# A change to a kernel

A Trainium2 kernel in raw Bass. Each change is traced through the code before it is run; then its result is given, and at the end why.

## The inputs

From the reference program:

~~~python
kernel_name = 'mk_perceiver_d1_seqx_r8_d2a0ea'
~~~

The reference program's inputs, by name, type and shape:

~~~text
x: float32 [128, 32, 128]
ctx_768: float32 [128, 257, 96]
L0_xattn_Wq: float32 [128, 1024]
L0_xattn_Wk: float32 [96, 1024]
L0_xattn_Wv: float32 [96, 1024]
L0_xattn_Wo: float32 [1024, 128]
L0_xattn_bo: float32 [128]
L0_attn_mix_k: float32 [1, 1, 128]
L0_attn_mix_v: float32 [1, 1, 128]
L0_attn_mix_r: float32 [1, 1, 128]
L0_attn_W_key: float32 [128, 128]
L0_attn_W_value: float32 [128, 128]
L0_attn_W_receptance: float32 [128, 128]
L0_attn_W_output: float32 [128, 128]
L0_attn_time_decay: float32 [16]
L0_attn_time_first: float32 [16]
L0_ffn_Wr: float32 [8, 128]
L0_ffn_br: float32 [8]
L0_ffn_W1: float32 [8, 512, 128]
L0_ffn_b1: float32 [8, 512]
L0_ffn_W2: float32 [8, 128, 512]
L0_ffn_b2: float32 [8, 128]
~~~

## The kernel

This version passes the check below. Parts that the changes do not touch are left out, as marked.

~~~python
from contextlib import ExitStack
import concourse.bass as bass
from concourse import mybir
ALU = mybir.AluOpType
ACT = mybir.ActivationFunctionType
AX = mybir.AxisListType
F32 = mybir.dt.float32
F16 = mybir.dt.float16
I32 = mybir.dt.int32
U32 = mybir.dt.uint32
P = 128
EPS = 1e-5
FMAX = 3.4028234663852886e38
def wait(eng, sem, value):
    if isinstance(value, int) and value <= 0:
        return
    eng.wait_ge(sem, value)
class Chain:
    def __init__(self, eng, sem):
        self.eng, self.sem, self.base, self.count = eng, sem, 0, 0
    def at(self, base):
        self.base, self.count = base, 0
    def link(self, ins):
        self.count += 1
        ins.then_inc(self.sem, 1)
        self.eng.wait_ge(self.sem, self.base + self.count)
    def mark(self, ins):
        self.count += 1
        ins.then_inc(self.sem, 1)
def perceiver_layer_kernel(nc, x, ctx, ctxT, WqT, WkT, WvT, Wo, bo, mixT, W4T, WrT, br, W1T, b1T_d, W2T, b2, out):
    B, N, C = x.shape
    _, M, CC = ctx.shape
    HD = WqT.shape[0]
    H = 16
    D = HD // H
    SCALE = float(D) ** -0.5
    TOK = B * N
    G = TOK // P
    GB = P // N
    QT = H * N // P
    Q = H * N
    MC = M // P
    LAST = M - 1
    assert M == MC * P + 1 and Q == 512
    NP2 = 2
    CH = 8
    CT = G // CH
    SEQ = CT * GB
    T = CT * P
    E = WrT.shape[1]
    FF = W1T.shape[2]
    FC = FF // P
    HS = C // H
    R3 = 3
    MG = 2
    MS = MG * GB
    MT = MG * P
    MCH = G // MG
    LR = R3 * QT
    RW = C + 3
    NT = G + E
    UN = 4
    PK = 8
    NK = NT // PK
    FAR = 1 << 20
    top = ExitStack()
    def sb(name, shape, dt=F32):
        return top.enter_context(nc.sbuf_tensor(name, shape, dt))
    def sem(name):
        return top.enter_context(nc.semaphore(name))
    with top:
        quad = top.enter_context(nc.psum_tensor("quad", [P, 4, 512], F32))
        bank = [quad[:, i, :] for i in range(4)]
        bank += [top.enter_context(nc.psum_tensor(f"bank{i}", [P, 512], F32)) for i in range(4, 8)]
        R = sb("R", [P, G, RW])
        X = R[:, :, 0:C]
# ... lines 77 to 94 left out
        NQ = 4
        GQ = G // NQ
# ... lines 97 to 155 left out
        s_pad = sem("s_pad")
        s_ctx = [sem(f"s_ctx{i}") for i in range(NP2)]
        s_ctxT = [sem(f"s_ctxT{i}") for i in range(NP2)]
        s_chi = sem("s_chi")
        s_clo = sem("s_clo")
        s_c256 = sem("s_c256")
        s_ch = sem("s_ch")
# ... lines 163 to 170 left out
        s_nmax = sem("s_nmax")
        s_exp = sem("s_exp")
        s_Ph = sem("s_Ph")
        s_Pl = sem("s_Pl")
        s_Pm = sem("s_Pm")
        s_go = sem("s_go")
        s_PT = [sem(f"s_PT{i}") for i in range(NP2)]
        s_hl = sem("s_hl")
        s_hm = sem("s_hm")
        s_PV = sem("s_PV")
        s_rec = sem("s_rec")
# ... lines 182 to 201 left out
        s_row = sem("s_row")
        s_hot = sem("s_hot")
        s_cnt = sem("s_cnt")
        s_pos = sem("s_pos")
        s_te = sem("s_te")
        s_sorted = sem("s_sorted")
        s_route = sem("s_route")
        s_f = {n: sem("f_" + n) for n in ("xn", "xT", "xc", "lg", "rt")}
        s_xs = [sem(f"s_xs{u}") for u in range(4)]
        s_store = [sem(f"s_store{u}") for u in range(4)]
        s_t = {n: sem("t_" + n) for n in ("xn", "xT", "xh", "xl", "h", "hr", "hh", "hl", "y", "yb", "out")}
        block = top.enter_context(nc.Block())
        arena = ExitStack()
        def asb(name, shape, dt=F32):
            return arena.enter_context(nc.sbuf_tensor(name, shape, dt))
        x1h = asb("x1h", [P, TOK], F16)
        x1l = asb("x1l", [P, TOK], F16)
        bob = asb("bob", [P, C])
        Ahi = asb("Ahi", [P, H, CC], F16)
        Alo = asb("Alo", [P, H, CC], F16)
        Bhi = asb("Bhi", [CC, H, C], F16)
        Blo = asb("Blo", [CC, H, C], F16)
        raw = asb("raw", [P, NP2, GB, MC, CC])
        NC8 = NP2 * GB
        CW = CC + 1
        CS = CC + 2
        chi = asb("chi", [P, NC8, MC, CS], F16)
        clo = asb("clo", [P, NC8, MC, CS], F16)
        c256 = asb("c256", [P, CC])
        c256h = asb("c256h", [P, CS], F16)
        c256l = asb("c256l", [P, CS], F16)
        MP = M + 1
        rawT = asb("rawT", [CC, NP2, GB, MP])
        Z = asb("Z", [R3, B, CS], F16)
        cT = asb("cT", [CC, 4, 2, MP], F16)
        qh = asb("qh", [CC, NP2, GB, Q], F16)
        ql = asb("ql", [CC, NP2, GB, Q], F16)
        nmax = asb("nmax", [P, NP2, QT])
        rsum = asb("rsum", [P, NP2, QT])
        Pe = asb("Pe", [P, NP2, 2, MP])
        MK = MC * P
        PHL = asb("PHL", [P, NP2, QT * (2 * MK + P)], F16)
        Pmain = PHL[:, :, 0:QT * 2 * MK].rearrange("p n (t l k) -> p n t l k", t=QT, l=2)
        Plast = PHL[:, :, QT * 2 * MK:].rearrange("p n (t i) -> p n t i", t=QT)
        PT = asb("PT", [P, NP2, QT * (2 * MC + 1), P], F16)
        On = asb("On", [P, NP2, QT, CC])
        Ohl = asb("Ohl", [P, NP2, 2, QT, P], F16)
        warena = ExitStack()
        wqT = warena.enter_context(nc.sbuf_tensor("wqT", [P, H // 2, P], F32))
        wkT = warena.enter_context(nc.sbuf_tensor("wkT", [P, H // 2, CC], F32))
        wvT = warena.enter_context(nc.sbuf_tensor("wvT", [P, H // 2, CC], F32))
        wo_r = warena.enter_context(nc.sbuf_tensor("wo_r", [P, H // 2, C], F32))
        warena.close()
        OT = asb("OT", [P, NP2, 2 * QT, GB, P], F16)
        arena.close()
        late = ExitStack()
        def lsb(name, shape, dt=F32):
            return late.enter_context(nc.sbuf_tensor(name, shape, dt))
        w1r = lsb("w1r", [P, E, FF])
        w2fr = lsb("w2fr", [P, E, FF])
        W1h = lsb("W1h", [P, E, FF], F16)
        W1l = lsb("W1l", [P, E, FF], F16)
        W2h = lsb("W2h", [P, E, FF], F16)
        W2l = lsb("W2l", [P, E, FF], F16)
        wrT = lsb("wrT", [P, E])
        brb = lsb("brb", [P, E])
        b1T = lsb("b1T", [P, E * FC])
        b2b = lsb("b2b", [P, E, C + 1])
        desc = lsb("desc", [P, E])
        tri = lsb("tri", [P, P], F16)
        onesh = lsb("onesh", [P, P], F16)
        onesr = lsb("onesr", [P, G])
        kk = lsb("kk", [P, E, G])
        ti = lsb("ti", [P, NT, E])
        fill = lsb("fill", [P, RW])
        x3T = lsb("x3T", [P, 2, T])
        lg = lsb("lg", [P, G, E])
        eq = lsb("eq", [P, G, E])
        wt = lsb("wt", [P, G, E])
# ... lines 281 to 284 left out
        before = lsb("before", [P, G, E])
        slot = lsb("slot", [P, G, E])
        gt = lsb("gt", [P, E, G])
        tiles = lsb("tiles", [P, E])
        ends = lsb("ends", [P, E])
        offs = lsb("offs", [P, E])
        ge = lsb("ge", [P, NT, E])
        te = lsb("te", [P, NT])
        tep = lsb("tep", [P, NT])
        pkf = lsb("pkf", [P, NK])
        pk = lsb("pk", [P, NK], I32)
        posf = lsb("posf", [P, G])
        pos = lsb("pos", [P, G], U32)
        xs = lsb("xs", [P, UN, RW])
        xsn = lsb("xsn", [P, 2, C])
        xsh = lsb("xsh", [P, 2, P], F16)
        xsl = lsb("xsl", [P, 2, P], F16)
        hr = lsb("hr", [P, 2, FC, P])
        hh = lsb("hh", [P, UN, FC, P], F16)
        hl = lsb("hl", [P, UN, FC, P], F16)
        yb = lsb("yb", [P, UN, C + 1])
        yout = lsb("yout", [P, UN, C])
        idx = lsb("idx", [P, UN], U32)
        late.close()
        bankh = [b[:, :].bitcast(F16) for b in bank]
        zdram = nc.dram_tensor("last_rows", [R3, B, CS], F16, kind="Internal").ap()
        ORDER = (2, 3, 0, 1)
        xt_dram = x.rearrange("(g b) n c -> (b n) g c", b=GB)
        out_rows = out.rearrange("b n c -> (b n) c")
        sorted_rows = nc.dram_tensor("sorted_rows", [NT * P, RW], F32, kind="Internal").ap()
        ctx_main = ctx[:, 0:MC * P, :].rearrange("b (p s) c -> p b s c", s=MC)
        def heads(buf, k):
            return buf[:, :, :].rearrange("p (q two) c -> p two q c", two=2)[:, k % 2, 4 * (k // 2):4 * (k // 2) + 4, :]
        def where(it, j):
            return 8 * it + j, 2 * it + j // GB, j % GB, (j // GB) % NP2
        def pe_scores(n, par, b, s4):
            wait(nc.tensor, s_cTh, n + 1)
            wait(nc.tensor, s_cT, n + 1)
            for k, t in enumerate(ORDER):
                if t >= 2:
                    wait(nc.tensor, s_exp, QT * (n - 1) + k + 1)
                elif t == 0:
                    wait(nc.tensor, s_Pl, n)
                for i, (w, c) in enumerate(((qh, 0), (qh, 1), (ql, 0))):
                    last = nc.tensor.matmul(bank[t][:, 0:MP], w[:, par, b, t * P:(t + 1) * P],
                                            cT[:, s4, c, 0:MP], start=(i == 0), stop=(i == 2))
                last.then_inc(s_S, 1)
        QB = (0, 1, 2, 3)
        def pe_q(k, c, tok, b=4, free=None):
            wait(nc.tensor, s_ql, k if free is None else free)
            for hh in range(QT):
                h = QT * c + hh
                for k, (w, a) in enumerate(((Ahi, x1h), (Ahi, x1l), (Alo, x1h))):
                    last = nc.tensor.matmul(bank[b][0:CC, hh * P:(hh + 1) * P], w[:, h, :], a[:, tok],
                                            start=(k == 0), stop=(k == 2))
            last.then_inc(s_q, 1)
        O5 = bank[5][:, 0:QT * CW].rearrange("p (t c) -> p t c", c=CW)
        def pe_pv(n, par, s8, turns):
            wait(nc.tensor, s_PT[par], 16 * turns)
            if n_static(n) == 0:
                wait(nc.tensor, s_pad, 6)
                wait(nc.tensor, s_z, 16)
            wait(nc.tensor, s_On, n)
            for t in range(QT):
                for k, (hl, w) in enumerate(((0, chi), (0, clo), (1, chi))):
                    for c in range(MC):
                        nc.tensor.matmul(O5[:, t, :], PT[:, par, (2 * t + hl) * MC + c, :], w[:, s8, c, 0:CW],
                                         start=(k == 0 and c == 0), stop=False)
                z = Z[:, bass.ds(n, 1), 0:CW].rearrange("p o c -> p (o c)")
                last = nc.tensor.matmul(O5[:, t, :], PT[0:R3, par, QT * 2 * MC + t, :], z, start=False, stop=True)
            last.then_inc(s_PV, 1)
        def pe_y(n, part, gp, turns):
            if part == 0:
                for b in range(GB):
                    wait(nc.tensor, s_OT[GB * gp + b], 16 * turns)
                wait(nc.tensor, s_res, turns * 2 - 2 + gp)
            if n_static(n) == 6:
                wait(nc.tensor, s_abl, 8)
            for h in range(part * QT, part * QT + QT):
                for k, (hl, w) in enumerate(((0, Bhi), (0, Blo), (1, Bhi))):
                    o = OT[0:CC, gp, hl * QT + h // QT, :, :].rearrange("p b r -> p (b r)")[:, h % QT:GB * P:QT]
                    last = nc.tensor.matmul(bank[7][:, 0:C], o, w[:, h, :],
                                            start=(h == 0 and k == 0), stop=(h == H - 1 and k == 2))
            last.then_inc(s_y, 1)
        def n_static(n):
            return n if isinstance(n, int) else None
        def exists(n, last=B):
            return not isinstance(n, int) or 0 <= n < last
        def mixed(it, j):
            return (it, j - 1) if j >= 0 else (it - 1, 6)
        def pe_step(it, j):
            n, g, jj, gp = where(it, j)
            if exists(n + 1):
                if (j + 1) % GB == 0:
                    wait(nc.tensor, s_ql, n + 5)
                pe_scores(n + 1, ((j + 1) // GB) % NP2, (j + 1) % GB, (j + 1) % 4)
            if exists(n - 1):
                pe_pv(n - 1, (j - 1) % NP2, (j - 1) % NC8, 4 * it + (j - 1) // 2 + 1)
            if exists(n + 5):
                pe_q(n + 5, (j + 1) % GB, bass.ds(P * (g + 1 + (jj + 1) // GB), P))
# ... lines 385 to 390 left out
        def chunk(it, back):
            c = it - back
            return c if exists(c, MCH) else None
        UNIT = {4: 1, 6: 2, 8: 3, 10: 4, 12: 5, 14: 6, 15: 7}
        def pe_early(n):
            n = n_static(n)
            if n is not None and -1 <= n < 3:
# ... lines 398 to 400 left out
                for a in range(4):
                    lo, pair = (k % 2) * D, k // 2 * 4 + a
                    last = nc.tensor.matmul(bank[6][0:CC, a * C:(a + 1) * C], wvT[lo:lo + D, pair, :],
                                            wo_r[lo:lo + D, pair, :], start=True, stop=True)
                last.then_inc(s_ab, 1)
            if n in UNIT:
# ... lines 407 to 410 left out
        def act_early(n):
# ... lines 412 to 419 left out
            if n == 5:
                wait(nc.scalar, s_w2, 32)
                nc.scalar.activation(nlw[:, :], dcy, ACT.Exp).then_inc(s_texp, 1)
                wait(nc.scalar, s_m["zero"], 5)
            if n == 7:
                wait(nc.scalar, s_tdve, 2)
                wait(nc.scalar, s_tab, 1)
                nc.scalar.activation(apw[:, :], tt[:, :], ACT.Exp, scale=nlw2[:, 0:1]).then_inc(s_texp, 1)
        def act_x1h(u):
            wait(nc.scalar, s_x1T, u + 1)
            nc.scalar.activation(x1h[:, T * u:T * (u + 1)], bank[6 if u else 3][:, :], ACT.Copy).then_inc(s_x1h, 1)
        def dve_x1l(u):
            wait(nc.vector, s_x1h, u + 1)
            nc.vector.tensor_tensor(x1l[:, T * u:T * (u + 1)], bank[6 if u else 3][:, :], x1h[:, T * u:T * (u + 1)],
                                    ALU.subtract).then_inc(s_x1l, 1)
        def dve_moments1(groups):
            for k in groups:
                if k % GQ == 0:
                    nc.vector.wait_ge(s_x[k // GQ], 16)
                nc.vector.bn_stats(stats[:, k, :], X[:, k, :]).then_inc(s_ln, 1)
            for k in groups:
                nc.vector.wait_ge(s_ln, k + 1)
                nc.vector.bn_aggr(mv1[:, k, :], stats[:, k, :]).then_inc(s_mv1, 1)
        def dve_norm1(u):
            wait(nc.vector, s_x1T, u - 1)
            wait(nc.vector, s_rst1, u // 2 + 1)
            for t in range(CT):
                k = CT * u + t
                last = nc.vector.tensor_scalar(xn[:, u % 2, t, :], X[:, k, :], mv1[:, k, 0:1], rst1[:, k:k + 1],
                                               ALU.subtract, ALU.mult)
            last.then_inc(s_xn1, 1)
        def dve_early(n):
# ... lines 452 to 475 left out
        def dve_early_end(n):
            n = n_static(n)
            if n is not None and -1 <= n < 3:
                k = n + 1
                wait(nc.vector, s_abh, 5 + k)
                nc.vector.tensor_tensor(heads(Blo, k), bank[6][0:CC, :].rearrange("p (a c) -> p a c", a=4),
                                        heads(Bhi, k), ALU.subtract).then_inc(s_abl, 1)
            if n in UNIT:
                dve_x1l(UNIT[n])
# ... lines 485 to 502 left out
        def pool_bo(u):
            wait(nc.gpsimd, s_bob, 16)
            wait(nc.gpsimd, s_xn1, u + 1)
            xc = X[:, CT * u:CT * (u + 1), :]
            nc.gpsimd.tensor_tensor(xc, xc, bob[:, :].unsqueeze(1).broadcast_to([P, CT, C]), ALU.add).then_inc(s_bo, 1)
        def pool_early(n):
            n = n_static(n)
            if n in (2, 6, 10):
                pool_rstd1({2: 1, 6: 2, 10: 3}[n])
            if n in UNIT:
                pool_bo(UNIT[n])
            if n == 3:
                pool_tables()
# ... lines 516 to 542 left out
        def pe_mix(it, j, n):
# ... lines 544 to 552 left out
                last.then_inc(s_m["xT"], 1)
            if j == 0 and chunk(it, 2) is not None:
                if n_static(it) == 2:
                    wait(nc.tensor, s_m["w"], 2)
                    wait(nc.tensor, s_tab, 5)
                    wait(nc.tensor, s_w2, 32)
                nc.tensor.matmul(bank[6][:, 0:MT], wka[:, :], xT33[:, :, 1:N + 1], start=True, stop=False)
                nc.tensor.matmul(bank[6][:, 0:MT], wkb[:, :], xT33[:, :, 0:N], start=False, stop=True)\
                    .then_inc(s_m["k"], 1)
            if j == 5 and chunk(it, 3) is not None:
                c = it - 3
                wait(nc.tensor, s_m["o"], c + 1)
                for t in range(MG):
                    last = nc.tensor.matmul(bank[6][:, t * P:(t + 1) * P], oT[:, t * P:(t + 1) * P],
                                            w2T[:, 3, :], start=True, stop=True)
                last.then_inc(s_m["y"], 1)
            if j == 1 and chunk(it, 2) is not None:
                nc.tensor.matmul(bank[6][:, 0:MT], blk[:, :], ek[:, :], start=True, stop=True).then_inc(s_m["sum"], 1)
            if j == 2 and chunk(it, 2) is not None:
                wait(nc.tensor, s_m["xm"], it - 1)
                nc.tensor.matmul(bank[6][:, 0:MT], w2T[:, 1, :], xm[:, 0, :], start=True, stop=True).then_inc(s_m["v"], 1)
            if j == 3 and chunk(it, 2) is not None:
                nc.tensor.matmul(bank[6][:, 0:MT], w2T[:, 2, :], xm[:, 1, :], start=True, stop=True).then_inc(s_m["r"], 1)
        def n_par(j):
            return j % NP2
        def act_step(it, j):
            n, g, jj, gp = where(it, j)
            if exists(n + 4):
                par, first = ((j + 4) // GB) % NP2, (j + 4) % GB == 0
                turns = it + 1 + ((j + 4) // GB - ((j + 4) // GB) % NP2) // NP2
                if first:
                    wait(nc.scalar, s_ctx[par], 16 * turns)
                act_chi(n + 4, (j + 4) % NC8, par, (j + 4) % GB)
                if first:
                    wait(nc.scalar, s_ctxT[par], 16 * turns)
                act_cT(n + 4, (j + 4) % 4, par, (j + 4) % GB)
            if exists(n + 1):
                p = n_par(j + 1)
                for k, t in enumerate(ORDER):
                    if k == 0:
                        wait(nc.scalar, s_Pm, n)
                    if k % 2 == 0:
                        wait(nc.scalar, s_nmax, 2 * (n + 1) + k // 2 + 1)
                    dst = Pe[:, p, t - 2, :] if t >= 2 else bank[t][:, 0:MP]
                    nc.scalar.activation(dst, bank[t][:, 0:MP], ACT.Exp, bias=nmax[:, p, t:t + 1]).then_inc(s_exp, 1)
                    if k == 1:
                        wait(nc.scalar, s_PT[p], 16 * (4 * it + (j + 1) // 2))
                    if k % 2:
                        src = Pe[:, p, :, 0:MK] if t >= 2 else quad[:, 0:2, 0:MK]
                        wait(nc.scalar, s_exp, QT * (n + 1) + k + 1)
                        nc.scalar.activation(Pmain[:, p, t - 1:t + 1, 0, :], src, ACT.Copy).then_inc(s_Ph, 1)
            if exists(n + 5):
                act_q(n + 5, (gp + 1 + (jj + 1) // GB) % NP2, (j + 1) % GB)
            if exists(n - 1):
                p = n_par(j - 1)
                wait(nc.scalar, s_OT[(j - 3) % 8], 16 * (it + (j - 3) // 8 + 1))
                wait(nc.scalar, s_On, n)
                nc.scalar.activation(Ohl[:, p, 0, :, 0:CC], On[:, p, :, :], ACT.Copy).then_inc(s_Oh, 1)
            act_mix(*mixed(it, j))
            act_early(n)
        def act_chi(n, s8, par, b):
            wait(nc.scalar, s_PV, n - 7)
            nc.scalar.activation(chi[:, s8, :, 0:CC], raw[:, par, b, :, :], ACT.Copy).then_inc(s_chi, 1)
        def act_cT(n, s4, par, b):
            wait(nc.scalar, s_S, QT * (n - 3))
            nc.scalar.activation(cT[:, s4, 0, :], rawT[:, par, b, :], ACT.Copy).then_inc(s_cTh, 1)
        def act_mix(it, j):
            if j == -1 and chunk(it, 2) is not None:
                c = it - 2
                wait(nc.scalar, s_m["k"], c)
                wait(nc.scalar, s_m["xm"], c)
                wait(nc.scalar, s_m["xT"], c + 1)
                nc.scalar.activation(xT33[:, :, 1:N + 1], time(bank[6][:, 0:MT]), ACT.Copy).then_inc(s_m["xc"], 1)
            if j == 0 and chunk(it, 2) is not None:
                c = it - 2
                wait(nc.scalar, s_m["ekv"], c)
                wait(nc.scalar, s_m["k"], c + 1)
                nc.scalar.activation(ek[:, :], bank[6][:, 0:MT], ACT.Exp).then_inc(s_m["ek"], 1)
            if j == 1 and chunk(it, 2) is not None:
                c = it - 2
                wait(nc.scalar, s_m["dn"], c)
                wait(nc.scalar, s_m["fab"], 2 * c)
                wait(nc.scalar, s_m["sum"], c + 1)
                nc.scalar.activation(esum[:, :], bank[6][:, 0:MT], ACT.Copy).then_inc(s_m["esum"], 1)
            if j == 3 and chunk(it, 2) is not None:
                c = it - 2
                wait(nc.scalar, s_m["er1"], c)
                wait(nc.scalar, s_m["r"], c + 1)
                nc.scalar.activation(er[:, :], bank[6][:, 0:MT], ACT.Exp, scale=-1.0).then_inc(s_m["er"], 1)
                wait(nc.scalar, s_m["dm"], c)
                wait(nc.scalar, s_m["er"], c + 1)
                nc.scalar.activation(er1[:, :], er[:, :], ACT.Copy, bias=1.0).then_inc(s_m["er1"], 1)
        def q_view(buf, par, c):
            return buf[:, par, :, c * P:(c + 1) * P].rearrange("p b (t h) -> p h b t", h=QT)
        def act_q(k, par, c, b=4):
            wait(nc.scalar, s_q, k + 1)
            wait(nc.scalar, s_S, QT * (k - c) - QT * GB)
            nc.scalar.activation(q_view(qh, par, c), bank[b][0:CC, :].rearrange("p (h b t) -> p h b t", h=QT, b=GB),
                                 ACT.Copy).then_inc(s_qh, 1)
        def dve_q(k, par, c, b=4):
            wait(nc.vector, s_qh, k + 1)
            nc.vector.tensor_tensor(q_view(ql, par, c), bank[b][0:CC, :].rearrange("p (h b t) -> p h b t", h=QT, b=GB),
                                    q_view(qh, par, c), ALU.subtract).then_inc(s_ql, 1)
        def dve_max(n, p, pair):
            wait(nc.vector, s_S, QT * n + 2 * pair + 2)
            t = ORDER[2 * pair]
            nc.vector.tensor_reduce(nmax[:, p, t:t + 2], quad[:, t:t + 2, 0:M], AX.X, ALU.max, negate=True)\
                .then_inc(s_nmax, 1)
        def dve_step(it, j):
            n, g, jj, gp = where(it, j)
            if exists(n + 1):
                dve_max(n + 1, n_par(j + 1), 0)
            dve_stat_waits(it, j, g, jj)
            if exists(n + 1):
                dve_max(n + 1, n_par(j + 1), 1)
            dve_stat(it, j, g, jj, gp)
            dve_mix_a(*mixed(it, j))
            if jj == 2 and exists(g - 2, G):
                wait(nc.vector, s_m["stat"], g - 1)
            if exists(n - 1):
                p = n_par(j - 1)
                wait(nc.vector, s_Oh, n - 2)
                wait(nc.vector, s_Ol, n - 2)
                wait(nc.vector, s_PV, n)
                nc.vector.reciprocal(rsum[:, p, :], O5[:, :, CC]).then_inc(s_rec, 1)
                wait(nc.vector, s_rec, n)
                nc.vector.tensor_tensor(On[:, p, :, :], O5[:, :, 0:CC], rsum[:, p, :].unsqueeze(2).broadcast_to([P, QT, CC]),
                                        ALU.mult).then_inc(s_On, 1)
            if exists(n + 1):
                p = n_par(j + 1)
                wait(nc.vector, s_Ph, 2 * (n + 1) + 2)
                nc.vector.tensor_copy(Plast[:, p, 0:2, 0:2], quad[:, 0:2, MK:MP]).then_inc(s_hl, 1)
                nc.vector.tensor_tensor(Pmain[:, p, 0:2, 1, :], quad[:, 0:2, 0:MK], Pmain[:, p, 0:2, 0, :], ALU.subtract)
                wait(nc.vector, s_hl, n + 2)
                nc.vector.tensor_tensor(Plast[:, p, 0:2, 2:3], quad[:, 0:2, MK:M], Plast[:, p, 0:2, 0:1],
                                        ALU.subtract).then_inc(s_Pl, 1)
            dve_mix_b(*mixed(it, j))
            if exists(n + 5):
                dve_q(n + 5, (gp + 1 + (jj + 1) // GB) % NP2, (j + 1) % GB)
            if jj == 2 and exists(g - 2, G):
                nc.vector.bn_aggr(mv[:, gp, :], stats2[:, gp, :]).then_inc(s_m["mv"], 1)
            dve_early(n)
            dve_mix_c(*mixed(it, j))
            if jj == 1 and exists(g - 2, G):
                wait(nc.vector, s_y, n - 5)
                tile = X[:, bass.ds(g - 2, 1), :].rearrange("p o c -> p (o c)")
                nc.vector.tensor_tensor(tile, tile, bank[7][:, 0:C], ALU.add).then_inc(s_res, 1)
            dve_mix_end(*mixed(it, j))
            dve_early_end(n)
        def dve_stat_waits(it, j, g, jj):
            if jj == 2 and exists(g - 2, G):
                wait(nc.vector, s_m["mv"], g - 3)
                wait(nc.vector, s_m["xd"], it - 1)
                wait(nc.vector, s_res, g - 1)
            it, j = mixed(it, j)
            if j == 6 and chunk(it, 3) is not None:
                wait(nc.vector, s_m["res"], it - 2)
        def dve_stat(it, j, g, jj, gp):
            if jj == 2 and exists(g - 2, G):
                nc.vector.bn_stats(stats2[:, gp, :],
                                   X[:, bass.ds(g - 2, 1), :].rearrange("p o c -> p (o c)")).then_inc(s_m["stat"], 1)
            it, j = mixed(it, j)
            if j == 6 and chunk(it, 3) is not None:
                c = it - 3
                for t in range(MG):
                    nc.vector.bn_stats(stats[:, bass.ds(MG * c + t, 1), :].rearrange("p o s -> p (o s)"),
                                       X[:, bass.ds(MG * c + t, 1), :].rearrange("p o c -> p (o c)")).then_inc(s_m["stat3"], 1)
        def dve_scans(c, k, half):
            wait(nc.vector, s_m["st"], 2 * c - 1 + k)
            wait(nc.vector, s_m["fab"], 2 * c + 1 + k)
            for b in range(half * MS // 2, (half + 1) * MS // 2):
                last = nc.vector.tensor_tensor_scan(cs[:, 1 - k, b, 1:N + 1], onesn[:, :],
                                                    fab[:, 1 - k, b * N:(b + 1) * N], 0.0, ALU.mult, ALU.add)
            last.then_inc(s_m["cs"], 1)
        def dve_state(c, k):
            wait(nc.vector, s_m["sst"], 2 * c)
            wait(nc.vector, s_m["st"], 2 * c + 1 + k)
            nc.vector.tensor_scalar(scl[:, 1 - k, :], sraw[:, 1 - k, :], -FMAX, FMAX, ALU.max, ALU.min)\
                .then_inc(s_m["scl"], 1)
            wait(nc.vector, s_m["scl"], 2 * c + 1 + k)
            nc.vector.scalar_tensor_tensor(sst[:, 1 - k, :], sraw[:, 1 - k, :], FMAX, scl[:, 1 - k, :],
                                           ALU.is_le, ALU.mult).then_inc(s_m["sst"], 1)
        def dve_mix_a(it, j):
            if j in (3, 4) and chunk(it, 2) is not None:
                dve_scans(it - 2, j - 3, 0)
            if j in (5, 6) and chunk(it, 2) is not None:
                dve_state(it - 2, j - 5)
            if j == -1 and chunk(it, 3) is not None:
                c = it - 3
                wait(nc.vector, s_m["dm"], c)
                wait(nc.vector, s_m["esum"], c + 1)
                wait(nc.vector, s_m["sst"], 2 * c + 1)
                nc.vector.scalar_tensor_tensor(den[:, :], esum[:, :], nlw[:, 1:2], sst[:, 1, :], ALU.mult, ALU.add)\
                    .then_inc(s_m["dn"], 1)
        def dve_mix_b(it, j):
            if j in (3, 4) and chunk(it, 2) is not None:
                dve_scans(it - 2, j - 3, 1)
            if j == -1 and chunk(it, 3) is not None:
                c = it - 3
                wait(nc.vector, s_m["o"], c)
                wait(nc.vector, s_m["sst"], 2 * c + 2)
                nc.vector.scalar_tensor_tensor(num[:, :], ekv[:, :], nlw[:, 1:2], sst[:, 0, :], ALU.mult, ALU.add)\
                    .then_inc(s_m["num"], 1)
                wait(nc.vector, s_m["rec"], c)
                wait(nc.vector, s_m["er1"], c + 1)
                wait(nc.vector, s_m["dn"], c + 1)
                nc.vector.scalar_tensor_tensor(denm[:, :], den[:, :], 1e-6, er1[:, :], ALU.max, ALU.mult)\
                    .then_inc(s_m["dm"], 1)
        def dve_mix_c(it, j):
            if j == 0 and chunk(it, 3) is not None:
                c = it - 3
                wait(nc.vector, s_m["o"], c)
                wait(nc.vector, s_m["dm"], c + 1)
                nc.vector.reciprocal(rec[:, :], denm[:, :]).then_inc(s_m["rec"], 1)
        def dve_mix_end(it, j):
            if j == 5 and chunk(it, 3) is not None:
                c = it - 3
                wait(nc.vector, s_m["y"], c + 1)
                xc = X[:, bass.ds(MG * c, MG), :]
                nc.vector.tensor_tensor(xc, xc, bank[6][:, 0:MT].rearrange("p (t c) -> p t c", t=MG), ALU.add)\
                    .then_inc(s_m["res"], 1)
            if j == 2 and chunk(it, 2) is not None:
                c = it - 2
                wait(nc.vector, s_m["fab"], 2 * c)
                wait(nc.vector, s_m["num"], c)
                wait(nc.vector, s_m["ek"], c + 1)
                wait(nc.vector, s_m["v"], c + 1)
                nc.vector.tensor_tensor(ekv[:, :], ek[:, :], bank[6][:, 0:MT], ALU.mult).then_inc(s_m["ekv"], 1)
        def pool_clo(n, s8, par, b):
            wait(nc.gpsimd, s_chi, n + 1)
            nc.gpsimd.tensor_tensor(clo[:, s8, :, 0:CC], raw[:, par, b, :, :], chi[:, s8, :, 0:CC], ALU.subtract)\
                .then_inc(s_clo, 1)
        def pool_cT(n, s4, par, b):
            wait(nc.gpsimd, s_cTh, n + 1)
            nc.gpsimd.tensor_tensor(cT[:, s4, 1, :], rawT[:, par, b, :], cT[:, s4, 0, :], ALU.subtract)\
                .then_inc(s_cT, 1)
        def pool_step(it, j):
            n, g, jj, gp = where(it, j)
            if exists(n + 4):
                pool_clo(n + 4, (j + 4) % NC8, ((j + 4) // GB) % NP2, (j + 4) % GB)
                pool_cT(n + 4, (j + 4) % 4, ((j + 4) // GB) % NP2, (j + 4) % GB)
            if exists(n + 1):
                p = n_par(j + 1)
                wait(nc.gpsimd, s_Ph, 2 * (n + 1) + 1)
                nc.gpsimd.tensor_tensor(Pmain[:, p, 2:4, 1, :], Pe[:, p, :, 0:MK], Pmain[:, p, 2:4, 0, :], ALU.subtract)
                nc.gpsimd.tensor_copy(Plast[:, p, 2:4, 0:2], Pe[:, p, :, MK:MP]).then_inc(s_hm, 1)
                wait(nc.gpsimd, s_hm, n + 2)
                nc.gpsimd.tensor_tensor(Plast[:, p, 2:4, 2:3], Pe[:, p, :, MK:M], Plast[:, p, 2:4, 0:1],
                                        ALU.subtract).then_inc(s_Pm, 1)
            if exists(n - 1):
                p = n_par(j - 1)
                wait(nc.gpsimd, s_Oh, n)
                nc.gpsimd.tensor_tensor(Ohl[:, p, 1, :, 0:CC], On[:, p, :, :], Ohl[:, p, 0, :, 0:CC], ALU.subtract)\
                    .then_inc(s_Ol, 1)
            pool_mix(*mixed(it, j))
            pool_early(n)
        def pool_mix(it, j):
            if j == 5 and chunk(it, 1) is not None:
                c = it - 1
                r = 6 * c
                wait(nc.gpsimd, s_m["mv"], MG * (c + 1))
                wait(nc.gpsimd, s_m["xn"], c)
                nc.gpsimd.tensor_tensor(vep[:, :], mv[:, :, 1], consts[:, 0, 0:MG], ALU.add).then_inc(s_m["rs"], 1)
                wait(nc.gpsimd, s_m["rs"], r + 1)
                nc.gpsimd.tensor_tensor(rs0[:, :], vep[:, :], consts[:, 1, 0:MG], ALU.pow).then_inc(s_m["rs"], 1)
                nc.gpsimd.tensor_tensor(rsv[:, :], vep[:, :], consts[:, 1, 0:MG], ALU.mult).then_inc(s_m["rs"], 1)
                wait(nc.gpsimd, s_m["rs"], r + 3)
                nc.gpsimd.tensor_tensor(rsq[:, :], rs0[:, :], rs0[:, :], ALU.mult).then_inc(s_m["rs"], 1)
                wait(nc.gpsimd, s_m["rs"], r + 4)
                nc.gpsimd.tensor_tensor(rsv[:, :], rsq[:, :], rsv[:, :], ALU.mult).then_inc(s_m["rs"], 1)
                wait(nc.gpsimd, s_m["rs"], r + 5)
                nc.gpsimd.tensor_tensor(rsc[:, :], rsv[:, :], consts[:, 2, 0:MG], ALU.add).then_inc(s_m["rs"], 1)
                wait(nc.gpsimd, s_m["rs"], r + 6)
                wait(nc.gpsimd, s_m["xT"], c)
                nc.gpsimd.tensor_tensor(rst2[:, :], rs0[:, :], rsc[:, :], ALU.mult).then_inc(s_m["rs2"], 1)
            if j == 6 and chunk(it, 1) is not None:
                c = it - 1
                nc.gpsimd.tensor_tensor(xd[:, :, :], X[:, bass.ds(MG * c, MG), :],
                                        mv[:, :, 0:1].broadcast_to([P, MG, C]), ALU.subtract).then_inc(s_m["xd"], 1)
                wait(nc.gpsimd, s_m["rs2"], c + 1)
                wait(nc.gpsimd, s_m["xd"], c + 1)
                nc.gpsimd.tensor_tensor(xn2[:, :, :], xd[:, :, :], rst2[:, :].unsqueeze(2).broadcast_to([P, MG, C]),
                                        ALU.mult).then_inc(s_m["xn"], 1)
            if j == -1 and chunk(it, 2) is not None:
                c = it - 2
                wait(nc.gpsimd, s_m["xc"], c + 1)
                nc.gpsimd.tensor_tensor(time(dx[:, :]), xT33[:, :, 1:N + 1], xT33[:, :, 0:N], ALU.subtract)\
                    .then_inc(s_m["dx"], 1)
            if j == 0 and chunk(it, 3) is not None:
# ... lines 842 to 874 left out
        LIT = B // 8
        def pipeline(eng, step):
            for i in range(5):
                for j in range(-1, 7):
                    step(i, j)
            with eng.Fori(5, LIT - 1) as it:
                for j in range(-1, 7):
                    step(it, j)
            for j in range(-1, 7):
                step(LIT - 1, j)
            for j in range(-1, 6):
                step(LIT, j)
        def drain_mix(step):
            step(LIT, 6)
            for i in (LIT + 1, LIT + 2):
                for j in range(-1, 7):
                    step(i, j)
            step(LIT + 3, -1)
        def time(a):
            return a.rearrange("p (s n) -> p s n", n=N)
        def over_seqs(a):
            return a.unsqueeze(1).broadcast_to([P, MS, N])
        def over_tiles(eng, step, routed=True):
            packs, experts = {}, {}
            def expert(s):
                q, digit = divmod(s, PK)
                if q not in packs:
                    packs[q] = eng.value_load(pk[0:1, q:q + 1], min_val=0, max_val=E ** PK - 1)
                if s not in experts:
                    experts[s] = (packs[q] // E ** digit) % E
                return experts[s]
            for it in range(NT // UN + 2):
                for u in range(1 - UN, 1):
                    step(it, u, lambda v: expert(UN * it + v))
        def dve_var(chain):
            chain.mark(nc.vector.tensor_tensor(tmpv[:, :], stats[:, :, 1], stats[:, :, 4], ALU.add))
            chain.mark(nc.vector.tensor_tensor(std[:, :], stats[:, :, 1], stats[:, :, 4], ALU.subtract))
            chain.link(nc.vector.tensor_tensor(rst[:, :], stats[:, :, 2], stats[:, :, 5], ALU.add))
            chain.mark(nc.vector.tensor_scalar(mean[:, :], tmpv[:, :], 0.5, None, ALU.mult))
            chain.link(nc.vector.scalar_tensor_tensor(varp[:, :], std[:, :], 0.25, std[:, :], ALU.mult, ALU.mult))
            chain.link(nc.vector.tensor_scalar(tmpv[:, :], rst[:, :], 1.0 / C, EPS, ALU.mult, ALU.add))
        def dve_rstd(chain):
            nc.vector.tensor_tensor(varp[:, :], varp[:, :], tmpv[:, :], ALU.add).then_inc(s_var, 1)
            nc.vector.wait_ge(s_var, 1)
            nc.vector.wait_ge(s_std, 1)
            chain.link(nc.vector.reciprocal(rst[:, :], std[:, :]))
            chain.link(nc.vector.tensor_tensor(tmpv[:, :], rst[:, :], rst[:, :], ALU.mult))
            chain.link(nc.vector.tensor_tensor(tmpv[:, :], tmpv[:, :], varp[:, :], ALU.mult))
            chain.link(nc.vector.tensor_scalar(tmpv[:, :], tmpv[:, :], -0.5, 1.5, ALU.mult, ALU.add))
            chain.link(nc.vector.tensor_tensor(rst[:, :], rst[:, :], tmpv[:, :], ALU.mult))
        def act_std():
            nc.scalar.wait_ge(s_var, 1)
            nc.scalar.activation(std[:, :], varp[:, :], ACT.Sqrt).then_inc(s_std, 1)
        def dve_norm(i, par, s):
            for t in range(CT):
                k = CT * i + t
                last = nc.vector.tensor_scalar(xn[:, par, t, :], X[:, bass.ds(k, 1), :].rearrange("p o c -> p (o c)"),
                                               mean[:, bass.ds(k, 1)],
                                               rst[:, bass.ds(k, 1)], ALU.subtract, ALU.mult)
            last.then_inc(s, 1)
        def pe_norm_T(par, b, s):
            for t in range(CT):
                last = nc.tensor.transpose(bank[b][:, t * P:(t + 1) * P], xn[:, par, t, :], identf[:, :])
            last.then_inc(s, 1)
        @block.sync
        def _(sp):
            GX = G // NQ
            def load_x(i):
                sp.dma_start(X[:, GX * i:GX * (i + 1), :], xt_dram[:, GX * i:GX * (i + 1), :]).then_inc(s_x[i], 16)
            def load_ctx(g, par):
                b0 = GB * g
                wait(sp, s_clo, GB * (g - 1))
                wait(sp, s_cT, GB * (g - 1))
                sp.dma_start(rawT[:, par, :, :], ctxT[bass.ds(b0, GB), :, :].rearrange("b c m -> c b m"))\
                    .then_inc(s_ctxT[par], 16)
                sp.dma_start(raw[:, par, :, 0:MC, :], ctx_main[:, bass.ds(b0, GB), :, :]).then_inc(s_ctx[par], 16)
# ... lines 951 to 969 left out
            def sp_step(it, j):
                n, g, jj, gp = where(it, j)
                ns = n_static(n)
                if exists(n):
                    p = n_par(j)
                    wait(sp, s_PV, n - 1)
                    sp.sem_inc(s_go)
                    wait(sp, s_Pl, n + 1)
                    sp.sem_inc(s_go)
                    wait(sp, s_Pm, n + 1)
                    if ns == 0:
                        sp.wait_ge(s_pad, 6)
# ... lines 982 to 985 left out
                if exists(n - 2):
# ... lines 987 to 992 left out
                    sp.sem_inc(s_go)
                    sp.dma_start(OT[:, (j - 2) // GB % NP2, :, (j - 2) % GB, :], Ohl[:, n_par(j - 2), :, :, :], transpose=True)\
                        .then_inc(s_OT[(j - 2) % 8], 16)
            pipeline(sp, sp_step)
# ... lines 997 to 1009 left out
            def load_tile(s, u):
                wait(sp, s_t["xn"], s - UN + 1)
                wait(sp, s_t["yb"], s - UN + 1)
                sp.dma_start(xs[:, u, :], sorted_rows[bass.ds(P * s, P), :]).then_inc(s_xs[u], 16)
# ... lines 1014 to 1021 left out
        def _(pool):
# ... lines 1023 to 1038 left out
            pool.wait_ge(s_ch, 1)
            nc.gpsimd.tensor_tensor(c256l[:, 0:CC], c256[:, :], c256h[:, 0:CC], ALU.subtract).then_inc(s_ch, 1)
            nc.gpsimd.memset(chi[:, :, :, CC:CS], 1.0).then_inc(s_pad, 1)
            nc.gpsimd.memset(clo[:, :, :, CC:CS], 0.0).then_inc(s_pad, 1)
            nc.gpsimd.memset(Plast[:, :, :, R3:P], 0.0).then_inc(s_pad, 1)
            nc.gpsimd.memset(Ohl[:, :, :, :, CC:P], 0.0).then_inc(s_pad, 1)
            for b in range(GB - 1):
# ... lines 1046 to 1097 left out
        def _(act):
# ... lines 1099 to 1117 left out
            for k in range(2 * E):
                dst, src = ((W1h, w1r), (W2h, w2fr))[k % 2]
                act.wait_ge(s_w3r[k // 4], 32)
                nc.scalar.activation(dst[:, k // 2, :], src[:, k // 2, :], ACT.Copy).then_inc(s_w3h, 1)
            act.wait_ge(s_te, 1)
            act.wait_ge(s_f["lg"], CH)
            def act_tile(it, u, expert):
                s = UN * it + u
                if exists(s, NT):
# ... lines 1127 to 1131 left out
                    for f in range(FC):
                        last = nc.scalar.activation(hr[:, v, f, :], bank[2 + v][:, f * P:(f + 1) * P], ACT.Relu,
                                                    bias=b1T[:, bass.ds(FC * e + f, 1)])
                    last.then_inc(s_t["hr"], 1)
                if exists(s + 2, NT):
# ... lines 1137 to 1144 left out
        def pe_warm(count):
            for _ in range(count):
                nc.tensor.matmul(bank[2][:, 0:P], identf[:, :], identf[:, :], start=True, stop=True)
        @block.tensor
        def _(pe):
# ... lines 1150 to 1152 left out
            for k in range(4):
                for a in range(4):
                    lo, pair = (k % 2) * D, k // 2 * 4 + a
                    last = nc.tensor.matmul(bank[4 + k][:, a * CC:(a + 1) * CC], wqT[lo:lo + D, pair, :],
                                            wkT[lo:lo + D, pair, :], start=True, stop=True)
                last.then_inc(s_ab, 1)
            pe_warm(10)
# ... lines 1160 to 1220 left out
        def _(dve):
            dve_moments1(range(GQ))
            for k in range(4):
                dve.wait_ge(s_abh, k + 1)
                nc.vector.scalar_tensor_tensor(heads(Alo, k), bank[4 + k][:, 0:4 * CC].rearrange("p (a c) -> p a c", a=4),
                                               SCALE, heads(Ahi, k), ALU.mult, ALU.subtract).then_inc(s_abl, 1)
                if k == 0:
                    dve_norm1(0)
# ... lines 1229 to 1266 left out
            dve.wait_ge(s_route, r.count)
            r.mark(nc.vector.tensor_tensor(before[:, :, :], run[:, :, :], cnt[:, :, :], ALU.subtract))
            r.link(nc.vector.tensor_tensor(gt[:, :, :], run[:, G - 1, :].unsqueeze(2).broadcast_to([P, E, G]), kk[:, :, :],
                                           ALU.is_gt))
            r.link(nc.vector.tensor_reduce(tiles[:, :], gt[:, :, :], AX.X, ALU.add))
            r.link(nc.vector.tensor_tensor_scan(ends[:, :], onesr[:, 0:E], tiles[:, :], 0.0, ALU.mult, ALU.add))
            r.mark(nc.vector.tensor_tensor(ge[:, :, :], ti[:, :, :], ends[:, :].unsqueeze(1).broadcast_to([P, NT, E]),
                                           ALU.is_ge))
            r.link(nc.vector.tensor_tensor(offs[:, :], ends[:, :], tiles[:, :], ALU.subtract))
            r.link(nc.vector.scalar_tensor_tensor(before[:, :, :], offs[:, :].unsqueeze(1).broadcast_to([P, G, E]), float(P),
                                                  before[:, :, :], ALU.mult, ALU.add))
# ... lines 1278 to 1289 left out
            for k in range(2 * E):
                hi, lo = ((W1h, W1l), (W2h, W2l))[k % 2]
                dve.wait_ge(s_w3h, k + 1)
                src = (w1r, w2fr)[k % 2]
                nc.vector.tensor_tensor(lo[:, k // 2, :], src[:, k // 2, :], hi[:, k // 2, :], ALU.subtract)\
                    .then_inc(s_w3l, 1)
            dve.wait_ge(s_te, 1)
            def dve_tile(it, u, expert):
                s = UN * it + u
                if exists(s + 2, NT):
                    v = u % 2
                    wait(dve, s_t["h"], s + 1)
                    wait(dve, s_t["xh"], s + 3)
                    nc.vector.tensor_tensor(xsl[:, v, :], bank[v][:, 0:P], xsh[:, v, :], ALU.subtract)\
                        .then_inc(s_t["xl"], 1)
                if exists(s + 3, NT):
# ... lines 1306 to 1308 left out
                    nc.vector.tensor_scalar(xsn[:, v, :], xs[:, w, 0:C], xs[:, w, C + 1:C + 2], xs[:, w, C + 2:C + 3],
                                            ALU.subtract, ALU.mult).then_inc(s_t["xn"], 1)
                if exists(s, NT):
                    wait(dve, s_t["y"], s - 3)
                    wait(dve, s_t["hh"], s + 1)
                    nc.vector.tensor_tensor(hl[:, u % UN, :, :], hr[:, u % 2, :, :], hh[:, u % UN, :, :], ALU.subtract)\
                        .then_inc(s_t["hl"], 1)
                if exists(s - 2, NT):
# ... lines 1317 to 1324 left out
_OUTS = [((128, 32, 128), 'float32')]
def kernel(**inputs):
# ... lines 1327 to 1332 left out
    B, M, CC = ctx.shape
    C = given['x'].shape[2]
    main = ctx[:, :M - 1].reshape(B, (M - 1) // 2, 2, CC).transpose(0, 3, 2, 1).reshape(B, CC, M - 1)
    w1, w2 = given['L0_ffn_W1'], given['L0_ffn_W2']
    E, FF, _ = w1.shape
    FC = FF // C
# ... lines 1339 to 1351 left out
    for i, a in enumerate(laid):
        a = _np.ascontiguousarray(a)
        arrays[f"in_{i}_dram"] = a
        args.append(nc.dram_tensor(f"in_{i}_dram", a.shape, _mybir.dt.from_np(a.dtype), kind="ExternalInput").ap())
    for i, (shape, dtype) in enumerate(_OUTS):
        dt = _mybir.dt.from_np(_np.dtype(dtype))
        args.append(nc.dram_tensor(f"out_{i}_dram", shape, dt, kind="ExternalOutput").ap())
# ... lines 1359 to 1362 left out
~~~

## The check

Each version is built for the chip and then run in the instruction-level simulator with its race detector on. The run must end, and the outputs must be finite and agree with the reference within bounds. A version can fail by a data race, a semaphore race, a deadlock, NaN or inf, wrong values, a read of memory that it has not written, or a refusal by the build. The simulator fills memory that was never written with NaN and refuses most reads of bytes that still belong to an earlier tile. The race detector takes semaphore waits and drains, with what follows from them, as order. Queue order serves between TensorE's matmuls and transposes, except in the row-tile case below; on another engine it does not order a compute instruction's write after an earlier compute instruction's read, whatever the distance. It also counts as data races, when nothing orders them, two engines on one PSUM bank and 32-partition quadrant, reads included; two matmuls from different row tiles of one tiling mode into one bank and quadrant; and two Pool instructions in which different Q7 cores both read or both write the same 16 partitions, the cores being counted from each operand's start partition. A wait on an engine's compute instruction covers its earlier compute instructions. Most reads of SBUF or PSUM bytes last written under another tensor's name are refused, padding included.

## Change 1, to the kernel above

~~~diff
--- before.py
+++ after.py
@@ -238,7 +238,6 @@
         ql = asb("ql", [CC, NP2, GB, Q], F16)
         nmax = asb("nmax", [P, NP2, QT])
         rsum = asb("rsum", [P, NP2, QT])
-        Pe = asb("Pe", [P, NP2, 2, MP])
         MK = MC * P
         PHL = asb("PHL", [P, NP2, QT * (2 * MK + P)], F16)
         Pmain = PHL[:, :, 0:QT * 2 * MK].rearrange("p n (t l k) -> p n t l k", t=QT, l=2)
@@ -321,9 +320,9 @@
             wait(nc.tensor, s_cTh, n + 1)
             wait(nc.tensor, s_cT, n + 1)
             for k, t in enumerate(ORDER):
-                if t >= 2:
-                    wait(nc.tensor, s_exp, QT * (n - 1) + k + 1)
-                elif t == 0:
+                if k == 0:
+                    wait(nc.tensor, s_Pm, n)
+                if k == 2:
                     wait(nc.tensor, s_Pl, n)
                 for i, (w, c) in enumerate(((qh, 0), (qh, 1), (ql, 0))):
                     last = nc.tensor.matmul(bank[t][:, 0:MP], w[:, par, b, t * P:(t + 1) * P],
@@ -340,6 +339,7 @@
             last.then_inc(s_q, 1)
         O5 = bank[5][:, 0:QT * CW].rearrange("p (t c) -> p t c", c=CW)
         def pe_pv(n, par, s8, turns):
+            wait(nc.tensor, s_clo, n + 1)
             wait(nc.tensor, s_PT[par], 16 * turns)
             if n_static(n) == 0:
                 wait(nc.tensor, s_pad, 6)
@@ -589,16 +589,13 @@
             if exists(n + 1):
                 p = n_par(j + 1)
                 for k, t in enumerate(ORDER):
-                    if k == 0:
-                        wait(nc.scalar, s_Pm, n)
                     if k % 2 == 0:
                         wait(nc.scalar, s_nmax, 2 * (n + 1) + k // 2 + 1)
-                    dst = Pe[:, p, t - 2, :] if t >= 2 else bank[t][:, 0:MP]
-                    nc.scalar.activation(dst, bank[t][:, 0:MP], ACT.Exp, bias=nmax[:, p, t:t + 1]).then_inc(s_exp, 1)
+                    nc.scalar.activation(bank[t][:, 0:MP], bank[t][:, 0:MP], ACT.Exp, bias=nmax[:, p, t:t + 1]).then_inc(s_exp, 1)
                     if k == 1:
                         wait(nc.scalar, s_PT[p], 16 * (4 * it + (j + 1) // 2))
                     if k % 2:
-                        src = Pe[:, p, :, 0:MK] if t >= 2 else quad[:, 0:2, 0:MK]
+                        src = quad[:, t - 1:t + 1, 0:MK]
                         wait(nc.scalar, s_exp, QT * (n + 1) + k + 1)
                         nc.scalar.activation(Pmain[:, p, t - 1:t + 1, 0, :], src, ACT.Copy).then_inc(s_Ph, 1)
             if exists(n + 5):
@@ -658,6 +655,14 @@
             t = ORDER[2 * pair]
             nc.vector.tensor_reduce(nmax[:, p, t:t + 2], quad[:, t:t + 2, 0:M], AX.X, ALU.max, negate=True)\
                 .then_inc(s_nmax, 1)
+        def dve_low(n, p, pair, s_h, s_l):
+            t = ORDER[2 * pair]
+            wait(nc.vector, s_Ph, 2 * n + pair + 1)
+            nc.vector.tensor_copy(Plast[:, p, t:t + 2, 0:2], quad[:, t:t + 2, MK:MP]).then_inc(s_h, 1)
+            nc.vector.tensor_tensor(Pmain[:, p, t:t + 2, 1, :], quad[:, t:t + 2, 0:MK], Pmain[:, p, t:t + 2, 0, :], ALU.subtract)
+            wait(nc.vector, s_h, n + 1)
+            nc.vector.tensor_tensor(Plast[:, p, t:t + 2, 2:3], quad[:, t:t + 2, MK:M], Plast[:, p, t:t + 2, 0:1],
+                                    ALU.subtract).then_inc(s_l, 1)
         def dve_step(it, j):
             n, g, jj, gp = where(it, j)
             if exists(n + 1):
@@ -667,6 +672,8 @@
                 dve_max(n + 1, n_par(j + 1), 1)
             dve_stat(it, j, g, jj, gp)
             dve_mix_a(*mixed(it, j))
+            if exists(n + 1):
+                dve_low(n + 1, n_par(j + 1), 0, s_hm, s_Pm)
             if jj == 2 and exists(g - 2, G):
                 wait(nc.vector, s_m["stat"], g - 1)
             if exists(n - 1):
@@ -680,12 +687,7 @@
                                         ALU.mult).then_inc(s_On, 1)
             if exists(n + 1):
                 p = n_par(j + 1)
-                wait(nc.vector, s_Ph, 2 * (n + 1) + 2)
-                nc.vector.tensor_copy(Plast[:, p, 0:2, 0:2], quad[:, 0:2, MK:MP]).then_inc(s_hl, 1)
-                nc.vector.tensor_tensor(Pmain[:, p, 0:2, 1, :], quad[:, 0:2, 0:MK], Pmain[:, p, 0:2, 0, :], ALU.subtract)
-                wait(nc.vector, s_hl, n + 2)
-                nc.vector.tensor_tensor(Plast[:, p, 0:2, 2:3], quad[:, 0:2, MK:M], Plast[:, p, 0:2, 0:1],
-                                        ALU.subtract).then_inc(s_Pl, 1)
+                dve_low(n + 1, p, 1, s_hl, s_Pl)
             dve_mix_b(*mixed(it, j))
             if exists(n + 5):
                 dve_q(n + 5, (gp + 1 + (jj + 1) // GB) % NP2, (j + 1) % GB)
@@ -791,14 +793,6 @@
             if exists(n + 4):
                 pool_clo(n + 4, (j + 4) % NC8, ((j + 4) // GB) % NP2, (j + 4) % GB)
                 pool_cT(n + 4, (j + 4) % 4, ((j + 4) // GB) % NP2, (j + 4) % GB)
-            if exists(n + 1):
-                p = n_par(j + 1)
-                wait(nc.gpsimd, s_Ph, 2 * (n + 1) + 1)
-                nc.gpsimd.tensor_tensor(Pmain[:, p, 2:4, 1, :], Pe[:, p, :, 0:MK], Pmain[:, p, 2:4, 0, :], ALU.subtract)
-                nc.gpsimd.tensor_copy(Plast[:, p, 2:4, 0:2], Pe[:, p, :, MK:MP]).then_inc(s_hm, 1)
-                wait(nc.gpsimd, s_hm, n + 2)
-                nc.gpsimd.tensor_tensor(Plast[:, p, 2:4, 2:3], Pe[:, p, :, MK:M], Plast[:, p, 2:4, 0:1],
-                                        ALU.subtract).then_inc(s_Pm, 1)
             if exists(n - 1):
                 p = n_par(j - 1)
                 wait(nc.gpsimd, s_Oh, n)
~~~

### Trace

1. The hunks in order.
 - `Pe` goes: 2·2·258·4 = 4128 bytes a partition; later arena tensors move down.
 - `pe_scores`: `s_exp` waits go; `s_Pm >= n` at k=0, `s_Pl >= n` at k=2 (t=0, as before).
 - `pe_pv`: adds `s_clo >= n+1`.
 - `act_step`: exp writes in place for banks 2 and 3 too; the `s_Pm` wait goes; the Copy reads `quad[:, t-1:t+1]`.
 - New `dve_low(n, p, pair, s_h, s_l)`: reads `quad`, writes `Plast` and `Pmain` low halves.
 - `dve_step`: pair 0 with `s_hm`, `s_Pm` after `dve_mix_a`; pair 1 with `s_hl`, `s_Pl` in the old place.
 - `pool_step`: its low-half block goes, with its `s_Ph`, `s_hm` waits and `s_Pm` increments.

2. Indices. ORDER = (2,3,0,1). On ACT, k=1 gives t=3, so source banks 2:4 and `Pmain` tiles 2:4; k=3 gives t=1, banks 0:2, tiles 0:2. In `dve_low`, pair 0 gives t=2 and pair 1 gives t=0. The widths agree: MK=256, M=257, MP=258. The scores matmul and the exp both fill 0:258, so columns 256 and 257 read by `quad[:, t:t+2, MK:MP]` are written first.

3. Counts. For index n, `s_Ph` reaches 2n+1 after pair 0 and 2n+2 after pair 1, matching `2 * n + pair + 1`. First trip, n=0: 1 and 2. n=60: 121 and 122. n=127: 255 and 256. `s_hm` and `s_hl` each gain one per index, so `s_h >= n+1` is exact. `s_hm` and `s_Pm` now have DVE as their only printed incrementer. `s_exp` keeps four increments per index and ACT's self wait QT·n+k+1 is right.

4. Can PE overwrite banks 2 and 3 while someone reads them? Before scores n, `s_Pm >= n` means pair 0 of n-1 finished its third instruction, which covers the two before it. That pair had waited for `s_Ph >= 2(n-1)+1`, so the exps and the Copy are finished. For n=0 the value is 0 and skipped, where the old `s_exp` value was negative or zero as well. Banks 0 and 1 hang on `s_Pl >= n`, and pair 1 of n-1 waited on the second Copy. Ordered.

5. Does ACT's in-place exp collide with DVE in a bank? The exp of banks 2 and 3 waits for `s_nmax >= 2n+1`, the reduction of both. While DVE runs pair 0 on banks 2 and 3, ACT is on 0 and 1, and DVE's pair 1 starts after ACT's Copy of those. ACT returns to bank 2 only after the next `dve_max`, whose `s_S` wait needs matmuls gated by `s_Pm`. No two engines meet in a bank and quadrant.

6. `Pmain` and `Plast` reuse. Index n writes the slot of n-2. ACT waits `s_PT[p]` after k=1 and before its Copy: for j=1, index 2, that is 16·1. DVE enters `dve_low` only after the Copy. The transpose on SP waited for `s_Pl` and `s_Pm >= n+1`, so DVE's old reads and writes in the slot are behind it too. The third instruction reads `Plast[...,0:1]` after waiting on its own writer. The pad memset covers R3:P, disjoint from columns 0:3. The DMA increment lines are left out (982-985) and not guessed at.

7. `nmax` reuse. With ACT's `s_Pm` wait gone, can DVE overwrite `nmax[:, p]` of n-2? `dve_max(n, 0)` follows scores n, hence `s_Pm >= n`, hence ACT's first Copy of n-1, which is later on ACT than all exps of n-2. Closed.

8. `clo`. The old path from Pool's `clo` write to PE ran through Pool's `s_Pm`, SP and `s_PT`. It is broken now, but `s_clo >= n+1` stands in `pe_pv`; `load_ctx` uses `s_clo` as a count of finished batches, so n+1 means batch n. The same wait also covers ACT's rewrite of `chi`: `act_chi` waits `s_PV >= n-7`, pv n-8 waited for `s_clo >= n-7`, so Pool has read that `chi` slot. `cT` keeps explicit waits: `s_cT` at PE, `s_S` at ACT, `s_cTh` at Pool.

9. What else rode on the removed Pool links? `pool_bo` writes X, and DVE adds into X after `s_y`. Pool's later `s_Ol` should reach SP before the OT transpose (lines 987-992 left out); then `s_OT`, `pe_y`, `s_y`. Unit 1 is written at n=4, tile 4 is added past n=24. Old `s_Pm` for n preceded `Ol` of n-2 in the same Pool step, so it could not have replaced that wait. ACT's `esum` rewrite against Pool's `fab` read is carried by ACT's own wait on `fab`. Printed `pool_mix` parts wait for `mv`, `xn`, `xT`, `xc`, and `xc` implies `xm` of the previous chunk. Lines 842-874 are left out.

10. Deadlock. PE step n needs `s_Pm >= n+1`, from DVE step n-1, earlier there than the `s_Pl` it already required. Before pair 0 of n+1, DVE needs ACT's first Copy in step n: `s_PV` n-3, scores n, and `s_PT` of n-1. SP for n-1 needs `s_PV` n-2 and the lows of n-1 from DVE step n-2. None needs `On` of n-1, which now comes after pair 0 in DVE's step. PE's pv n-2 needs `s_On` n-2, from DVE step n-2. The new `s_clo` is made at Pool step n-4 against PE step n+1. In the first step, index 0 has no `s_PT` wait. At the end both sides stop at index 127. No cycle appears.

11. Addresses. `PHL` and what follows move by 4128 = 129·32 bytes, which keeps the 32-byte alignment the Trainium skill's DMA page asks for a transpose. Late tensors keep their addresses, so some now lie over other arena tensors than before. Their first writes are mostly in left-out lines; the printed weight casts come after the pipeline. Whether one early load falls over a live `PHL`, `PT` or `Ohl` cannot be decided from printed lines.

12. Legality. DVE reads two banks of PSUM with one PSUM tensor input per instruction and writes fp16 to SBUF; ACT writes fp32 to PSUM. Both are allowed, and Pool does not touch PSUM. The arithmetic is the same subtraction from the same exp values.

13. Weighing. No printed line yields a fault. The riskiest new access is DVE's read of banks 2 and 3 against the next scores matmuls, closed by `wait(nc.tensor, s_Pm, n)`; next is PE's read of `clo`, closed by `wait(nc.tensor, s_clo, n + 1)`. The leftover risk is a race in unseen lines that leaned on Pool's old waits or on the old layout. The forecast is a pass.

Verdict before the run: it passes the check (chance of passing: 82 in 100).

### Result

The version passed the check. It also gave the right result on a Trainium2 chip.

## Why change 1 passed

A near version failed with a data race:

~~~text
RaceCondition: Single-core race (core 0)
READ(clo) without proper synchronization with prior op WRITE(clo) which is Pool instruction #31, but this READ is only synchronized with Pool instructions through #30.
Prior Instruction I-983 :  PL TensorTensor wait:S[s_chi]>=1 out=[dt.float16@clo_set:[[1568, 128], [98, 2], [1, 96]]] in=[dt.float32@raw_set:[[1536, 128], [1, 192]], dt.float16@chi_set:[[1568, 128], [98, 2], [1, 96]]] op=AluOpType.subtract  update:S[s_clo]++1
[cut]
~~~

From that version to this one:

~~~diff
--- before.py
+++ after.py
@@ -340,4 +340,5 @@
         O5 = bank[5][:, 0:QT * CW].rearrange("p (t c) -> p t c", c=CW)
         def pe_pv(n, par, s8, turns):
+            wait(nc.tensor, s_clo, n + 1)
             wait(nc.tensor, s_PT[par], 16 * turns)
             if n_static(n) == 0:
~~~

The fragile place is `pe_pv`, where PE reads `clo`. In the starting kernel Pool wrote `clo` and later incremented `s_Pm`. SP waited for `s_Pm` before the transpose, and PE waited on `s_PT[par]`. A wait on an engine's compute instruction covers its earlier compute instructions, so this chain ordered the `clo` write without naming `s_clo`. The change moves the `s_Pm` increment to DVE in `dve_low`, so the wait on `s_Pm` no longer carries Pool's `clo` write to SP and from there to PE.

The near version shows the gap. Its message names the write `I-983`, Pool instruction #31, with `wait:S[s_chi]>=1` and slot 0, so it is `clo` of index 0. The read was synchronized only through Pool #30. The sole line added since is `wait(nc.tensor, s_clo, n + 1)`. For index 0 it waits for 1, the increment `I-983` itself makes.

In `pool_step`, `pool_cT` follows `pool_clo`, and `pe_scores` waits on `s_cT`, so indices from 3 on have a second cover. Indices 1 and 2 have it too: `pe_step` issues scores n+1 before `pe_pv` of n-1, so the pv of index 1 already follows a wait for `s_cT >= 4`, made in `pool_step` after all earlier `clo` work. Index 0 is converted before the pipeline, in left-out lines; likely its `clo` follows the `cT` work there.

The deciding rule comes from the check and the message: the cross-engine read needs a wait that reaches the writing instruction. The skill's overview likewise says engines synchronize only through semaphores.

The trace in hindsight. The forecast was right. Step 8 decided it: it found the broken path through `s_Pm`, SP and `s_PT`, and closed it with `s_clo >= n+1`. Step 8 did not notice that `s_cT` still covers `clo` from index 1 on, so the new wait is essential only for index 0. Steps 6, 9 and 11 leaned partly on left-out lines. The pass settles their doubts for the checker: no race arose from Pool's vanished waits in unseen code, and the 4128-byte shift broke nothing. The chip run gave the right result too. Step 10's claim of no cycle is confirmed.

To carry over. When an engine's block is moved to another engine and its semaphore goes with it, list that engine's other writes which consumers knew of only through that semaphore, and check the first indices, prepared before the loop, separately from the steady state.
